# A change to a kernel

A Trainium2 kernel in raw Bass. Each change is traced through the code before it is run; then its result is given, and at the end why.

## The kernel

This version passes the check below. Parts that the changes do not touch are left out, as marked.

~~~python
import concourse.bass as bass
from concourse import mybir
from contextlib import ExitStack
def gnn_kernel(nc, x, src, dst, edge_attr, edge_type, rel_w, rel_b, w_self, b_self, ln_g, ln_b,
               w1, b1, mlp_w1, mlp_b1, mlp_w2, mlp_b2, conv_w, conv_b, q_emb, out):
    f32, i32, bf16 = mybir.dt.float32, mybir.dt.int32, mybir.dt.bfloat16
    ALU, ACT, AX = mybir.AluOpType, mybir.ActivationFunctionType, mybir.AxisListType
    N, D = x.shape
    E = src.shape[0]
    R = rel_w.shape[0]
    H = mlp_w1.shape[1]
    P, J, K = 128, 3, 2
    GN, GE = P * J, P * K
    NG = -(-N // GN)
    NPAD = NG * GN
    RING = 8
    LAST = N - (NG - 1) * GN
    EP, EC, EB = 125, E // 125, 8
    NB = EC // EB
    MC, MG = 128, 4
    MB = MG * MC
    NMB = -(-E // MB)
    EPAD = NMB * MB
# ... lines 24 to 28 left out
    PARTS = 3
# ... lines 30 to 32 left out
    with ctx:
        scope = [ctx]
        def sb(name, shape, dt=f32):
            return scope[0].enter_context(nc.sbuf_tensor(name, shape, dt))
        def sem(name):
            return ctx.enter_context(nc.semaphore(name))
        def dram(name, rows, cols, dt=f32):
            return nc.dram_tensor(name, (rows, cols), dt, kind="Internal").ap()
        msg0 = dram("msg0", E + GE, D)
        rec = dram("rec", E + GE, 4, i32)
        dst_row = dram("dst_row", 1, E + GE)
        typ16 = dram("typ16", 1, EPAD, bf16)
        bias_parts = dram("bias_parts", PARTS, 3 * D, bf16)
# ... lines 46 to 55 left out
        group_base = sb("group_base", [P, NG])
        rel_id = sb("rel_id", [PARTS * R, 4])
# ... lines 58 to 61 left out
        rec_pad = sb("rec_pad", [P, K, 4], i32)
        w_rel = sb("w_rel", [D, R * D])
        b_part = sb("b_part", [PARTS * R, D], bf16)
        w_raw = sb("w_raw", [D, D])
        w_selfT = sb("w_selfT", [D, D])
        bias16 = sb("bias16", [PARTS, 3, J, D], bf16)
        ones16 = sb("ones16", [PARTS, P], bf16)
# ... lines 69 to 80 left out
        src_n = sb("src_n", [EP, EC], i32)
        dst_n = sb("dst_n", [EP, EC], i32)
        typ_n = sb("typ_n", [EP, EC], i32)
# ... lines 84 to 87 left out
        rec_n = sb("rec_n", [EP, EC, 4], i32)
        cnt = sb("cnt", [EP, NG + 1])
        e0_row = sb("e0_row", [1, NG], i32)
        nrm = sb("nrm", [EP, EC])
        next_n = sb("next_n", [EP, 1], i32)
        next_f = sb("next_f", [EP, 1])
        size_row = sb("size_row", [1, NG + 1])
        flag_f = sb("flag_f", [1, 2])
        flag_i = sb("flag_i", [1, 1], i32)
        flag_col = sb("flag_col", [EP, 1])
        ew_n, wc_n, ws_n = ssq, dotq, nrm
        own_dst = sb("own_dst", [EP, 1])
        row_f = sb("row_f", [EP, 4])
        trash_row = sb("trash_row", [EP, 1])
        row_i = sb("row_i", [EP, 1], i32)
        src_i = sb("src_i", [EP, 1], i32)
        dst_i = sb("dst_i", [EP, 1], i32)
        nums = sb("nums", [EP, 2])
        walk_sq = sb("walk_sq", [EP, 4, EP])
        walk_rows = sb("walk_rows", [EP, 4, D])
        ones_sq, lower, same, diag_n = (walk_sq[:, q, :] for q in range(4))
        val, tot, rows_s, rows_d = (walk_rows[:, q, :] for q in range(4))
        stage_ctx = ctx.enter_context(ExitStack())
        scope[0] = stage_ctx
        CB = 11
        cmp_t = sb("cmp_t", [EP, CB, EC])
        attr = sb("attr", [EP, AR, EB * D])
        prod = sb("prod", [EP, AR, EB * D])
        prod2 = sb("prod2", [EP, AR, EB * D])
        typ_b = sb("typ_b", [EP, EC], bf16)
        src_rows = sb("src_rows", [P, 2, MC], i32)
        src_rf = sb("src_rf", [P, 2, MC])
        src_c = sb("src_c", [MC, NC], i32)
        gat = sb("gat", [MC, GRING, D])
        typ_bc = sb("typ_bc", [P, 2, MB], bf16)
        rel_1h = sb("rel_1h", [PARTS * R, 2, MB], bf16)
        xm = sb("xm", [D, 2, R, MB])
        msum = sb("msum", [MC, 2, MG, D])
        b_rep = sb("b_rep", [PARTS * R, D])
        b_rest = sb("b_rest", [PARTS * R, D])
        b_cut = sb("b_cut", [PARTS * R, PARTS, D], bf16)
        b_pick = sb("b_pick", [PARTS * R, PARTS, D])
        bias_f = sb("bias_f", [1, 3, D])
        bias_rest = sb("bias_rest", [1, 3, D])
        bias_cut = sb("bias_cut", [1, PARTS, 3, D], bf16)
        dst_pad = sb("dst_pad", [1, GE])
        stage_ctx.close()
        scope[0] = ctx
        xa = sb("xa", [P, RING, J, D])
        xb = sb("xb", [P, RING, J, D])
        rec_tab = sb("rec_tab", [P, NG, K, 4], i32)
        G = sb("G", [P, RING, K, D])
        S = sb("S", [P, RING, K, J, P])
        yT = sb("yT", [P, 4, J, D])
        r = sb("r", [P, 4, J, D])
        st6a = sb("st6a", [P, 4, J, 6])
        mva = sb("mva", [P, 4, J, 2])
        sda = sb("sda", [P, 4, J])
        rsa = sb("rsa", [P, 4, J])
        nba = sb("nba", [P, 4, J])
        st6b = sb("st6b", [P, 4, J, 6])
        mvb = sb("mvb", [P, 4, J, 2])
        sdb = sb("sdb", [P, 4, J])
        rsb = sb("rsb", [P, 4, J])
        nbb = sb("nbb", [P, 4, J])
        o = sb("o", [P, 4, J, D])
        hx = sb("hx", [P, 4, J, D])
        drel_tab = sb("drel_tab", [P, NG, K])
        ew_tab = sb("ew_tab", [P, NG, K])
        simw_tab = sb("simw_tab", [P, NG, K])
        node16 = sb("node16", [P, NG, J, 2, PARTS], bf16)
        node_tab = sb("node_tab", [P, NG, J, 2])
        dinv2_tab = sb("dinv2_tab", [P, NG, J])
        gT = sb("gT", [D, 4, K, P])
        sT = sb("sT", [P, 2, J, GE])
        xdT = sb("xdT", [D, 2, GE])
        hh = sb("hh", [H, 4, K, P])
        th = sb("th", [P, 4, K])
        ew16 = sb("ew16", [P, 4, K, PARTS + 1], bf16)
        ew_rest = sb("ew_rest", [P, 4, K])
        dst_bc = sb("dst_bc", [P, RING, GE])
        node_id = sb("node_id", [P, NG, J])
        deg_tab = sb("deg_tab", [P, NG, J, 2])
        hx_all = hx[:, :, :, :].rearrange("p a j d -> p (a j d)")
        nt_y, nt_a, nt_d = (hx_all[:, q * NG * J:(q + 1) * NG * J] for q in range(3))
        extra_deg = xb[:, :, :, :].rearrange("p a j d -> p (a j d)")[:, 0:NG * J * 2].rearrange("p (g j t) -> p g j t", j=J, t=2)
        xb_all = xb[:, :, :, :].rearrange("p a j d -> p (a j d)")
        deg_parts = xb_all[:, NG * J * 2:NG * J * (3 + PARTS)].rearrange("p (g j t) -> p g j t", j=J, t=PARTS + 1)
        fe_parts = xb_all[:, 0:NG * K * 2 * PARTS].rearrange("p (g k t h) -> p g k t h", k=K, t=2, h=PARTS)
        xe = sT[:, :, :, :].rearrange("p a j e -> p (a j e)").rearrange("p (u j d) -> p u j d", j=J, d=D)
        bank = [ctx.enter_context(nc.psum_tensor(f"bank{i}", [P, 512], f32)) for i in range(8)]
        def bj(i):
# ... lines 180 to 185 stand in the diff
            def at(self, p, g, k=None):
                return ((g + self.passes.index(p) * NG) * self.per) + (self.per if k is None else k)
        weights_in = sem("weights_in")
        edges_in = sem("edges_in")
        consts = sem("consts")
        dve_own = sem("dve_own")
        cnt_done = sem("cnt_done")
        sums_done = sem("sums_done")
        rec_done = sem("rec_done")
        roots_done = sem("roots_done")
        e0_sum = sem("e0_sum")
        wsT_done = sem("wsT_done")
        wsT_copied = sem("wsT_copied")
        e0_ready = sem("e0_ready")
        attr_in = [sem(f"attr_in{i}") for i in range(AR)]
        b_ready = sem("b_ready")
        attr_mul = sem("attr_mul")
        attr_sq = sem("attr_sq")
        sum_used = sem("sum_used")
        pads_out = sem("pads_out")
        rec_out = sem("rec_out")
        src_in = sem("src_in")
        src_pad = sem("src_pad")
        src_steps = sem("src_steps")
        typ_ready = sem("typ_ready")
        typ_out = sem("typ_out")
        typ_in = [sem(f"typ_in{i}") for i in range(2)]
        gat_in = [sem(f"gat_in{i}") for i in range(GRING)]
        gat_started = sem("gat_started")
        msg_T = sem("msg_T")
        msg_sel = sem("msg_sel")
        msg_Z = sem("msg_Z")
        msg_act = sem("msg_act")
# ... lines 219 to 225 stand in the diff
        slot_free = sem("slot_free")
        table_ready = sem("table_ready")
        bias_cut_done = sem("bias_cut_done")
        bias_out = sem("bias_out")
        bias_in = sem("bias_in")
        flag_ready = sem("flag_ready")
        flag_sum = sem("flag_sum")
        cleared = sem("cleared")
        clear_done = sem("clear_done")
        chunk_go = sem("chunk_go")
        one_own = sem("one_own")
        one_diag = sem("one_diag")
        one_bc = sem("one_bc")
        one_row = sem("one_row")
        one_idx = sem("one_idx")
        one_msg = sem("one_msg")
        one_src = sem("one_src")
        one_dst = sem("one_dst")
        one_val = sem("one_val")
        one_sum = sem("one_sum")
        one_tot = sem("one_tot")
        one_added = sem("one_added")
        one_wc = sem("one_wc")
        walk_set = sem("walk_set")
        lower_made = sem("lower_made")
        one_T = sem("one_T")
        one_Tc = sem("one_Tc")
        one_hid = sem("one_hid")
        one_hh = sem("one_hh")
        one_log = sem("one_log")
        one_th = sem("one_th")
        extra_ready = sem("extra_ready")
        xe_in = [sem(f"xe_in{i}") for i in range(4)]
        nums_out = sem("nums_out")
# ... lines 260 to 266 stand in the diff
        Tc_done = PerGroup("Tc_done", (0, 1, 2, 4))
        H_done = PerGroup("H_done", (0, 1, 4))
        sum_done = PerGroup("sum_done", (1, 4))
        base_done = PerGroup("base_done", (0,))
        gam_done = PerGroup("gam_done", (0,))
        mid_done = PerGroup("mid_done", (0,))
        diag_done = PerGroup("diag_done", (4,))
        NORM = (0, 1, 4, 6)
        bn_done = PerGroup("bn_done", NORM)
        var_done = PerGroup("var_done", NORM)
        sd_done = PerGroup("sd_done", NORM)
        rs_done = PerGroup("rs_done", NORM)
        nb_done = PerGroup("nb_done", NORM)
        bn0_done = PerGroup("bn0_done", (0,))
        var0_done = PerGroup("var0_done", (0,))
        sd0_done = PerGroup("sd0_done", (0,))
        rs0_done = PerGroup("rs0_done", (0,))
        nb0_done = PerGroup("nb0_done", (0,))
        n0_done = PerGroup("n0_done", (0,))
        o_done = PerGroup("o_done", (0, 1, 3, 4, 5, 6))
        sT_done = PerGroup("sT_done", (2, 3))
        xd_done = PerGroup("xd_done", (2,))
        xdc_done = PerGroup("xdc_done", (2,))
        hp_done = PerGroup("hp_done", (2,))
        hh_done = PerGroup("hh_done", (2,))
        ep_done = PerGroup("ep_done", (2,))
        th_done = PerGroup("th_done", (2,))
        ew_done = PerGroup("ew_done", (2,))
        cut_done = PerGroup("cut_done", (2,), 3)
        dg_done = PerGroup("dg_done", (2,))
        fm_done = PerGroup("fm_done", (3,))
        fe_done = PerGroup("fe_done", (3,))
        deg_done = PerGroup("deg_done", (2,))
# ... lines 300 to 303 left out
        def run_steps(eng, stages):
            top = NG - 1 + max(lag for lag, _ in stages)
            for s in range(top + 1):
                for lag, stage in stages:
                    if 0 <= s - lag < NG:
                        stage(s - lag, (s - lag) % RING, (s - lag) // RING)
# ... lines 310 to 315 left out
            batch(NB - 1, 0, NB // 2)
        def cut(g, size):
            return slice(g * size, (g + 1) * size) if isinstance(g, int) else bass.ds(g * size, size)
        def early(g, k):
            return isinstance(g, int) and g < k
        PASS = [dict(gather=None, a=x, b=None, out=x1),
                dict(gather=x1, a=x1, b=None, out=x2),
                dict(gather=x2, a=x2, b=None, out=None),
                dict(gather=None, a=x2, b=None, out=x2s),
                dict(gather=x2s, a=x2, b=None, out=x3),
                dict(gather=x3, a=x3, b=None, out=h1),
                dict(gather=h1, a=h1, b=x3, out=out)]
        A_PASSES = [p for p, ps in enumerate(PASS) if ps["a"] is not None]
        G_PASSES = [p for p, ps in enumerate(PASS) if ps["gather"] is not None]
        O_PASSES = [p for p, ps in enumerate(PASS) if ps["out"] is not None]
        STORE_LAG = [12, 12, None, None, 12, None, None]
# ... lines 332 to 339 stand in the diff
            tail = 16 if u == (NG - 1) % RING and (p > 0 or (isinstance(n, int) and n == NG // RING)) else 0
            return (n + A_PASSES.index(p) * uses(u, RING)) * 16 + 16 + tail
        def side_count(p, u, n):
            return (n + (0, 2, 3, 6).index(p) * uses(u, RING)) * 16 + 16
        def stored_before(p, u, n):
            return (n * 2 + u // 4 + O_PASSES.index(p) * uses(u % 4, 4)) * 16
        full, rest = LAST // J, LAST % J
        def store_of(eng, p):
            def stage(g, u, n):
                eng.wait_ge(o_done.sem, o_done.at(p, g))
                rows = flat(o, u % 4)
                if p == len(PASS) - 1 and isinstance(g, int) and g == NG - 1:
                    r0 = g * GN
                    eng.dma_start(out[r0:r0 + full * J, :].rearrange("(p j) d -> p (j d)", j=J), rows[0:full, :]).then_inc(stored[u % 4], 16)
                    eng.dma_start(out[r0 + full * J:N, :].rearrange("(p j) d -> p (j d)", j=rest),
                                  rows[full:full + 1, 0:rest * D]).then_inc(stored[u % 4], 16)
                else:
                    eng.dma_start(PASS[p]["out"][cut(g, GN), :].rearrange("(p j) d -> p (j d)", j=J), rows).then_inc(stored[u % 4], 16)
# ... lines 358 to 362 left out
        def col(table, g):
            return table[:, g, :] if isinstance(g, int) else table[:, bass.ds(g, 1), :].rearrange("p a w -> p (a w)")
        def S16(u, k):
            return S[:, u, k, :, :].rearrange("p j n -> p (j n)").bitcast(bf16)[:, 0:GN].rearrange("p (j n) -> p j n", j=J)
        def sT16(u, j):
            return sT[:, u % 2, j, :].bitcast(bf16)[:, 0:GE]
# ... lines 369 to 372 left out
        def cell(table, g, j, t=None):
            if t is None:
                return table[:, g, j:j + 1] if isinstance(g, int) else table[:, bass.ds(g, 1), j]
            return table[:, g, j, t:t + 1] if isinstance(g, int) else table[:, bass.ds(g, 1), j, t]
# ... lines 377 to 381 left out
        def flagged(eng):
            return eng.value_load(flag_i[0:1, 0:1], min_val=0, max_val=1)
# ... lines 384 to 391 left out
        def _(sp):
# ... lines 393 to 395 left out
            sp.dma_start(src_rows[NCB - 1:NCB, 1, 0:E - (NC - 1) * MC], src[(NC - 1) * MC:E].rearrange("(a e) -> a e", a=1)).then_inc(src_in, 16)
            sp.dma_start(src_n[:, :], src.rearrange("(p c) -> p c", p=EP)).then_inc(edges_in, 16)
            sp.dma_start(dst_n[:, :], dst.rearrange("(p c) -> p c", p=EP)).then_inc(edges_in, 16)
            sp.dma_start(next_n[0:EP - 1, :], dst[EC:E].rearrange("(p c) -> p c", c=EC)[:, 0:1], allow_slow_non_contiguous=True).then_inc(edges_in, 16)
            sp.dma_start(next_n[EP - 1:EP, :], dst[E - 1:E].rearrange("(p c) -> p c", c=1)).then_inc(edges_in, 16)
# ... lines 401 to 403 left out
            loads = [(w_rel[:, :].rearrange("d (r o) -> d r o", r=R), rel_w.rearrange("r d o -> d r o")),
                     (w_raw[:, :], w_self),
                     (gam[:, :], row(ln_g).to_broadcast((P, D))), (bet[:, :], row(ln_b).to_broadcast((P, D))),
                     (w1_sb[:, :], w1), (mw1[:, 0, :], mlp_w1[0:D, :]), (mw1[:, 1, :], mlp_w1[D:2 * D, :]),
                     (mb1[:, :], mlp_b1.rearrange("(n a) -> n a", a=1)), (mw2[:, :], mlp_w2),
                     (mb2[:, :], row(mlp_b2).to_broadcast((P, 1))), (cw[:, :], conv_w),
                     (qb[:, :], row(q_emb).to_broadcast((P, D)))]
            loads += [(bias_f[0:1, q, :], row(v)) for q, v in enumerate((b_self, b1, conv_b))]
            loads += [(b_rep[q * R:(q + 1) * R, :], rel_b) for q in range(PARTS)]
# ... lines 413 to 417 left out
            sp.dma_start(typ16[0:1, 0:E].rearrange("a (p c) -> (a p) c", p=EP), typ_b[:, :]).then_inc(typ_out, 16)
            sp.dma_start(typ16[0:1, E:EPAD], zero_pad[0:1, 0:(EPAD - E) // 2].bitcast(bf16)).then_inc(typ_out, 16)
            sp.dma_start(msg0[EPAD:E + GE, :].rearrange("(p k) d -> p (k d)", k=K), zero_pad[0:(E + GE - EPAD) // K, :]).then_inc(pads_out, 16)
            sp.dma_start(rec[E:E + GE, :].rearrange("(p k) d -> p (k d)", k=K),
                         rec_pad[:, :, :].rearrange("p k d -> p (k d)")).then_inc(pads_out, 16)
            sp.dma_start(dst_row[:, E:E + GE], dst_pad[:, :]).then_inc(pads_out, 16)
# ... lines 424 to 429 left out
            def attr_load(i):
# ... lines 431 to 433 left out
                for lo, hi in ((0, 112), (112, EP)):
                    sp.dma_start(attr[lo:hi, i % AR, :], attr_v[lo:hi, cut(i, EB * D)]).then_inc(attr_in[i % AR], 16)
            def type_load(b):
                if b >= 2:
                    sp.wait_ge(msg_sel, b - 1)
                sp.dma_start(typ_bc[:, b % 2, :], typ16[0:1, cut(b, MB)].to_broadcast((P, MB))).then_inc(typ_in[b % 2], 16)
            sp.wait_ge(typ_out, 32)
            type_load(0)
            type_load(1)
            for b in range(NMB):
                if 0 <= b + 2 - ATTR_AT < NB:
                    attr_load(b + 2 - ATTR_AT)
                if b + 2 < NMB:
                    type_load(b + 2)
                if b == REC_AT + 1:
                    sp.wait_ge(rec_done, 1)
# ... lines 450 to 460 stand in the diff
                with sp.Fori(0, (NPAD + P) // P // K) as i:
                    sp.dma_start(extra.rearrange("(p r) d -> p (r d)", p=P)[:, cut(i, K * D)], zero_pad[:, :]).then_inc(cleared, 16)
                sp.wait_ge(cleared, (PRE.index(p) + 1) * 16 * ((NPAD + P) // P // K))
                if p == 4:
                    for j in range(J):
                        sp.dma_start(node_num.rearrange("(g p j) t -> p j g t", p=P, j=J)[:, j], node_tab[:, :, j, :],
                                     allow_slow_non_contiguous=True).then_inc(nums_out, 16)
                    sp.wait_ge(nums_out, 16 * J)
                sp.sem_inc(clear_done, 1)
                if p == 0:
                    with sp.Fori(0, EC) as c:
                        sp.wait_ge(chunk_go, start_of(0, c))
                        sp.sem_inc(slot_free, 1)
                        sp.dma_start(rows_s, msg0[0:E, :].rearrange("(p c) d -> p (c d)", p=EP)[:, cut(c, D)]).then_inc(one_msg, 16)
                sp.wait_ge(extra_ready, PRE.index(p) + 1)
                if p == 2:
# ... lines 477 to 479 left out
            for p, ps in enumerate(PASS):
                if p in PRE:
                    with sp.If(flag > 0):
                        walk(p)
                def load_extra(g, u, n, p=p):
                    used = {0: H_done, 1: T_done, 4: T_done, 5: agg_done, 6: agg_done}[p]
                    if not early(g, 4):
                        sp.wait_ge(used.sem, used.at(p, g - 4))
                        sp.sem_inc(slot_free, 1)
                    sp.dma_start(xe[:, u % 4, :, :].rearrange("p j d -> p (j d)"),
                                 extra[cut(g, GN), :].rearrange("(p j) d -> p (j d)", j=J)).then_inc(xe_in[u % 4], 16)
                def load(g, u, n, p=p, ps=ps):
                    last = isinstance(g, int) and g == NG - 1
                    if not early(g, RING):
                        for used in FREE[p]:
                            sp.wait_ge(used.sem, used.at(p, g - RING))
# ... lines 496 to 504 stand in the diff
                        sp.dma_start(dst_bc[:, u, :], dst_row[0:1, bass.ds(e0, GE)].to_broadcast((P, GE))).then_inc(side_in[u], 16)
                    if p == 0 and last:
                        r0 = g * GN
                        sp.dma_start(flat(xa, u)[0:full, :], x[r0:r0 + full * J, :].rearrange("(p j) d -> p (j d)", j=J)).then_inc(xa_in[u], 16)
                        sp.dma_start(flat(xa, u)[full:full + 1, 0:rest * D],
                                     x[r0 + full * J:N, :].rearrange("(p j) d -> p (j d)", j=rest)).then_inc(xa_in[u], 16)
                    elif ps["a"] is not None:
                        sp.dma_start(flat(xa, u), ps["a"][cut(g, GN), :].rearrange("(p j) d -> p (j d)", j=J)).then_inc(xa_in[u], 16)
                    if ps["b"] is not None:
                        sp.dma_start(flat(xb, u), ps["b"][cut(g, GN), :].rearrange("(p j) d -> p (j d)", j=J)).then_inc(side_in[u], 16)
                stores = [(STORE_LAG[p], store_of(sp, p))] if STORE_LAG[p] is not None else []
                if p in XE_PASSES:
                    with sp.If(flag > 0):
                        run_steps(sp, stores + [(4, load_extra), (0, load)])
                    with sp.Else():
# ... lines 520 to 530 left out
        def _(pool):
# ... lines 532 to 543 left out
            nc.gpsimd.memset(ew16[:, :, :, PARTS:PARTS + 1], 1.0)
            nc.gpsimd.memset(ones16[:, :], 1.0)
            nc.gpsimd.iota(node_iota[:, :, :], pattern=[[1, J], [J, P]], base=0, channel_multiplier=0, allow_small_or_imprecise_dtypes=True)
            nc.gpsimd.iota(group_base[:, :], pattern=[[GN, NG]], base=0, channel_multiplier=0, allow_small_or_imprecise_dtypes=True)
            nc.gpsimd.iota(node_id[:, :, :], pattern=[[GN, NG], [1, J]], base=0, channel_multiplier=J, allow_small_or_imprecise_dtypes=True)
# ... lines 549 to 556 left out
            def msg_gather(n):
# ... lines 558 to 560 left out
                pool.indirect_dma_start(gat[:, n % GRING, :], None, x, bass.IndirectOffsetOnAxis(
                    ap=src_c[:, n:n + 1], axis=0)).then_inc(gat_in[n % GRING], 16)
            def attr_times_q(i):
# ... lines 564 to 566 left out
                nc.gpsimd.tensor_tensor(out=prod[:, i % AR, :].rearrange("p (c d) -> p c d", d=D),
                                        in0=attr[:, i % AR, :].rearrange("p (c d) -> p c d", d=D),
                                        in1=qb[0:EP, :].unsqueeze(1).to_broadcast((EP, EB, D)), op=ALU.mult).then_inc(attr_mul, 1)
            pool.wait_ge(weights_in, 16 * NW)
            for b in range(NMB):
# ... lines 572 to 577 left out
            def walk(p):
# ... lines 579 to 586 left out
                with pool.Fori(0, EC) as c:
                    nc.gpsimd.tensor_copy(src_i[:, :], src_n[:, cut(c, 1)])
                    nc.gpsimd.tensor_copy(dst_i[:, :], dst_n[:, cut(c, 1)]).then_inc(one_idx, 1)
                    pool.wait_ge(one_idx, chunk(p, c) + 1)
                    pool.sem_inc(gat_started, 1)
                    if p != 0:
                        pool.indirect_dma_start(rows_s, None, TABLE[p], bass.IndirectOffsetOnAxis(ap=src_i[:, 0:1], axis=0)).then_inc(one_src, 16)
                    if p == 2:
                        pool.indirect_dma_start(rows_d, None, TABLE[p], bass.IndirectOffsetOnAxis(ap=dst_i[:, 0:1], axis=0)).then_inc(one_dst, 16)
                    if p == 4:
                        pool.indirect_dma_start(nums[:, :], None, node_num, bass.IndirectOffsetOnAxis(ap=dst_i[:, 0:1], axis=0)).then_inc(one_dst, 16)
# ... lines 598 to 601 left out
                    pool.indirect_dma_start(extra, bass.IndirectOffsetOnAxis(ap=row_i[:, 0:1], axis=0), tot, None,
# ... lines 603 to 608 left out
            def base(g, u, n):
                pool.wait_ge(xa_in[u], xa_count(0, u, n))
                nc.gpsimd.tensor_tensor(out=xb[:, u, :, :], in0=xa[:, u, :, :], in1=bet[:, :].unsqueeze(1).to_broadcast((P, J, D)),
                                        op=ALU.add).then_inc(base_done.sem, 1)
            def times_gamma(g, u, n):
                pool.wait_ge(n0_done.sem, n0_done.at(0, g))
                nc.gpsimd.tensor_tensor(out=hx[:, u % 4, :, :], in0=hx[:, u % 4, :, :], in1=gam[:, :].unsqueeze(1).to_broadcast((P, J, D)),
# ... lines 616 to 623 left out
            for p, ps in enumerate(PASS):
# ... lines 625 to 629 left out
                def gather(g, u, n, p=p, ps=ps):
                    if not early(g, RING):
                        pool.wait_ge(G_USED[p].sem, G_USED[p].at(p, g - RING))
                    pool.sem_inc(gat_started, 1)
                    for k in range(K):
                        pool.indirect_dma_start(G[:, u, k, :], None, ps["gather"], bass.IndirectOffsetOnAxis(
                            ap=rec_tab[:, g, k, 0:1], axis=0)).then_inc(G_in[u], 16)
                for g in range(NG):
                    gather(g, g % RING, g // RING)
        @block.scalar
        def _(act):
# ... lines 641 to 650 left out
            def msg_store(b):
                act.wait_ge(msg_act, b + 1)
                act.dma_start(msg0[cut(b, MB), :].rearrange("(c p) d -> p c d", p=MC), msum[:, b % 2, :, :]).then_inc(msg_out[b % 2], 16)
            act.wait_ge(wsT_done, 1)
            nc.scalar.activation(w_selfT[:, :], bank[5][:, 0:D], ACT.Copy).then_inc(wsT_copied, 1)
            for b in range(NMB):
                if 0 <= b + 1 - ATTR_AT < NB:
                    square(b + 1 - ATTR_AT)
                if b == REC_AT:
# ... lines 660 to 710 left out
            def gT_copy(g, u, n):
                act.wait_ge(T_done.sem, T_done.at(2, g))
                nc.scalar.activation(flat(gT, u % 4), bank[0][:, 0:GE], ACT.Copy).then_inc(Tc_done.sem, 1)
            def xdT_copy(g, u, n):
                act.wait_ge(xd_done.sem, xd_done.at(2, g))
                nc.scalar.activation(xdT[:, u % 2, :], bank[3][:, 0:GE], ACT.Copy).then_inc(xdc_done.sem, 1)
            def gelu(g, u, n):
                act.wait_ge(hp_done.sem, hp_done.at(2, g))
                nc.scalar.activation(flat(hh, u % 4), bank[4][0:H, 0:GE], ACT.Gelu, bias=mb1[:, 0:1]).then_inc(hh_done.sem, 1)
# ... lines 720 to 745 left out
        def _(dve):
            chain = [0]
            def link(ins):
                chain[0] += 1
                ins.then_inc(dve_own, 1)
                dve.wait_ge(dve_own, chain[0])
# ... lines 752 to 763 left out
            link(nc.vector.tensor_tensor(out=rel_id[:, 2:3], in0=rel_id[:, 2:3], in1=rel_id[:, 3:4], op=ALU.subtract))
# ... lines 765 to 768 left out
            link(nc.vector.tensor_tensor(out=b_rest[:, :], in0=b_rep[:, :], in1=b_cut[:, 0, :], op=ALU.subtract))
            link(nc.vector.tensor_copy(b_cut[:, 1, :], b_rest[:, :]))
            link(nc.vector.tensor_tensor(out=b_cut[:, 2, :], in0=b_rest[:, :], in1=b_cut[:, 1, :], op=ALU.subtract))
            for t in range(PARTS):
# ... lines 773 to 777 left out
            link(nc.vector.tensor_tensor(out=bias_rest[:, :, :], in0=bias_f[:, :, :], in1=bias_cut[:, 0, :, :], op=ALU.subtract))
            link(nc.vector.tensor_copy(bias_cut[:, 1, :, :], bias_rest[:, :, :]))
            nc.vector.tensor_tensor(out=bias_cut[:, 2, :, :], in0=bias_rest[:, :, :], in1=bias_cut[:, 1, :, :], op=ALU.subtract).then_inc(bias_cut_done, 1)
# ... lines 781 to 783 left out
            def msg_masks(b):
# ... lines 785 to 788 left out
                nc.vector.tensor_scalar(rel_1h[:, b % 2, :], typ_bc[0:PARTS * R, b % 2, :], rel_id[:, 0:1], None, ALU.is_equal)
# ... lines 790 to 793 left out
            def attr_sums(i):
                dve.wait_ge(attr_sq, i + 1)
                nc.vector.tensor_reduce(out=ssq[:, cut(i, EB)], in_=prod2[:, i % AR, :].rearrange("p (c d) -> p c d", d=D), axis=AX.X, op=ALU.add)
                dve.wait_ge(attr_mul, i + 1)
                nc.vector.tensor_reduce(out=dotq[:, cut(i, EB)], in_=prod[:, i % AR, :].rearrange("p (c d) -> p c d", d=D),
                                        axis=AX.X, op=ALU.add).then_inc(sum_used, 1)
            def count_edges(b0):
                w = min(CB, NG - b0)
                link(nc.vector.tensor_tensor(out=cmp_t[:, 0:w, :], in0=dstf[:, :].unsqueeze(1).to_broadcast((EP, w, EC)),
                                             in1=group_base[0:EP, b0:b0 + w].unsqueeze(2).to_broadcast((EP, w, EC)), op=ALU.is_lt))
# ... lines 804 to 810 left out
            def read_counts():
                dve.wait_ge(e0_sum, 1)
                nc.vector.tensor_copy(e0_row[:, :], bank[4][0:1, 0:NG]).then_inc(e0_ready, 1)
                link(nc.vector.tensor_copy(size_row[:, :], bank[4][0:1, 0:NG + 1]))
                nc.vector.tensor_scalar(flag_f[:, 1:2], size_row[:, NG:NG + 1], 0.0, None, ALU.is_gt)
                link(nc.vector.tensor_scalar(size_row[:, NG:NG + 1], size_row[:, NG:NG + 1], 0.0, float(E), ALU.mult, ALU.add))
                link(nc.vector.tensor_tensor(out=cnt[0:1, 0:NG], in0=size_row[:, 1:NG + 1], in1=size_row[:, 0:NG], op=ALU.subtract))
                link(nc.vector.tensor_reduce(out=flag_f[:, 0:1], in_=cnt[0:1, 0:NG], axis=AX.X, op=ALU.max))
                link(nc.vector.tensor_scalar(flag_f[:, 0:1], flag_f[:, 0:1], float(GE), None, ALU.is_gt))
# ... lines 820 to 823 left out
            def edge_records():
# ... lines 825 to 831 left out
                link(nc.vector.tensor_scalar(dotq[:, :], dotq[:, :], qn[0:EP, 2:3], None, ALU.mult))
                nc.vector.tensor_copy(rec_n[:, :, 0], src_n[:, :])
                link(nc.vector.tensor_scalar(typf[:, :], dstf[:, :], 1.0, flag_col[:, 0:1], ALU.add, ALU.mult))
                link(nc.vector.tensor_tensor(out=typf[:, :], in0=dstf[:, :], in1=typf[:, :], op=ALU.subtract))
                nc.vector.tensor_copy(rec_n[:, :, 1].bitcast(f32), typf[:, :])
                nc.vector.tensor_tensor(out=rec_n[:, :, 2].bitcast(f32), in0=dotq[:, :], in1=nrm[:, :], op=ALU.mult).then_inc(rec_done, 1)
            count_starts = list(range(0, NG, CB))
            for b in range(NMB):
                msg_masks(b)
                if b < len(count_starts):
                    count_edges(count_starts[b])
                if b == len(count_starts):
                    count_unsorted()
                if b == len(count_starts) + 2:
                    read_counts()
                if 0 <= b - ATTR_AT < NB:
# ... lines 848 to 853 stand in the diff
            def walk(p):
                dve.wait_ge(clear_done, PRE.index(p) + 1)
                if p == 0:
                    nc.vector.memset(ones_sq, 1.0).then_inc(walk_set, 1)
                    dve.wait_ge(walk_set, 1)
                if p == 2:
                    nc.vector.memset(val, 0.0).then_inc(walk_set, 1)
                    dve.wait_ge(walk_set, 2)
                    nc.vector.memset(val[:, 1:2], 1.0).then_inc(walk_set, 1)
                    dve.wait_ge(walk_set, 3)
                with dve.Fori(0, EC) as c:
                    step = [0]
                    def then(ins):
                        step[0] += 1
                        ins.then_inc(one_own, 1)
                        dve.wait_ge(one_own, chunk(p, c) * LINKS + step[0])
                    dve.wait_ge(chunk_go, start_of(p, c))
                    then(nc.vector.tensor_copy(own_dst[:, :], dstf[:, cut(c, 1)]))
# ... lines 872 to 876 left out
                    nc.vector.tensor_tensor(out=row_f[:, 2:3], in0=own_dst[:, :], in1=trash_row[:, :], op=ALU.subtract)
# ... lines 878 to 886 left out
                        ins = nc.vector.tensor_copy(val, rows_s)
                    elif p == 2:
                        dve.wait_ge(one_th, c + 1)
                        nc.vector.tensor_scalar(ew_n[:, cut(c, 1)], th[0:EP, 0, 0:1], 0.5, 0.5, ALU.mult, ALU.add)
                        ins = nc.vector.tensor_scalar(val[:, 0:1], th[0:EP, 0, 0:1], 0.5, 0.5, ALU.mult, ALU.add)
                    else:
                        if p == 4:
                            dve.wait_ge(one_dst, (c + EC) * 16 + 16)
                            nc.vector.tensor_tensor(out=ws_n[:, cut(c, 1)], in0=rec_n[:, cut(c, 1), 2].bitcast(f32), in1=nums[:, 1:2], op=ALU.mult)
                            nc.vector.tensor_tensor(out=wc_n[:, cut(c, 1)], in0=ew_n[:, cut(c, 1)], in1=nums[:, 0:1], op=ALU.mult).then_inc(one_wc, 1)
                            dve.wait_ge(one_wc, c + 1)
                        dve.wait_ge(one_src, among((1, 2, 4, 5, 6), p, c) * 16 + 16)
                        ins = nc.vector.tensor_scalar(val, rows_s, (wc_n if p == 4 else ws_n)[:, cut(c, 1)], None, ALU.mult)
                    ins.then_inc(one_val, 1)
                    dve.wait_ge(one_sum, chunk(p, c) + 1)
                    nc.vector.tensor_copy(tot, bank[2][0:EP, 0:D]).then_inc(one_tot, 1)
# ... lines 903 to 917 stand in the diff
                        to = S16(u, k) if p == 2 else S[:, u, k, :, :]
                        w, op = (None, ALU.bypass) if weight is None else (cell(weight, g, k), ALU.mult)
                        ins = nc.vector.tensor_scalar(to, node_iota[:, :, :], cell(drel_tab, g, k), w, ALU.is_equal, op)
                    ins.then_inc(S_done.sem, 1)
                return stage
            class Norm:
                def __init__(self, p, ready, source, st, m, sdt, rst, nbt, bn, var, sd_, rs_, nb_):
                    self.p, self.ready, self.source, self.st, self.m, self.rst, self.nbt = p, ready, source, st, m, rst, nbt
                    self.sdt, self.bn_, self.var_, self.sd_, self.rs_, self.nb_ = sdt, bn, var, sd_, rs_, nb_
                def sums(self, g, u, n):
                    dve.wait_ge(self.ready.sem, self.ready.at(self.p, g))
                    for j in range(J):
                        ins = nc.vector.bn_stats(self.st[:, u % 4, j, :], self.source(u)[:, j, :])
                    ins.then_inc(self.bn_.sem, 1)
                def variance(self, g, u, n):
                    dve.wait_ge(self.bn_.sem, self.bn_.at(self.p, g))
                    dve.sem_inc(aggr_started, 1)
                    for j in range(J):
                        ins = nc.vector.bn_aggr(self.m[:, u % 4, j, :], self.st[:, u % 4, j, :])
                    ins.then_inc(self.var_.sem, 1)
                def inverse(self, g, u, n):
                    dve.wait_ge(self.sd_.sem, self.sd_.at(self.p, g))
                    nc.vector.reciprocal(self.rst[:, u % 4, :], self.sdt[:, u % 4, :]).then_inc(self.rs_.sem, 1)
                def offset(self, g, u, n):
                    dve.wait_ge(self.rs_.sem, self.rs_.at(self.p, g))
                    nc.vector.scalar_tensor_tensor(out=self.nbt[:, u % 4, :], in0=self.m[:, u % 4, :, 0], scalar=-1.0,
                                                   in1=self.rst[:, u % 4, :], op0=ALU.mult, op1=ALU.mult).then_inc(self.nb_.sem, 1)
            def norm_out(p, ready, source):
                return Norm(p, ready, source, st6b, mvb, sdb, rsb, nbb, bn_done, var_done, sd_done, rs_done, nb_done)
            walk_if_flagged(0)
# ... lines 948 to 954 stand in the diff
                    dve.wait_ge(o_done.sem, o_done.at(1, g - 4))
                nc.vector.scalar_tensor_tensor(out=flat(r, u % 4), in0=bank[2 + u % 2][:, 0:J * D], scalar=0.0,
                                               in1=flat(xa, u), op0=ALU.max, op1=ALU.add).then_inc(sum_done.sem, 1)
            walk_if_flagged(1)
            outer = norm_out(1, sum_done, r_slot)
            run_steps(dve, [(5, outer.inverse), (4, outer.variance), (3, relu_sum), (0, S_of(1, None)), (5, outer.offset), (3, outer.sums)])
            def sT_of(p, used):
                def stage(g, u, n):
                    dve.wait_ge(side_in[u], side_count(p, u, n))
                    if not early(g, 2):
                        dve.wait_ge(used.sem, used.at(p, g - 2))
                    for j in range(J):
                        ins = nc.vector.tensor_scalar(sT16(u, j) if p == 3 else sT[:, u % 2, j, :], dst_bc[:, u, :], cell(node_id, g, j), None, ALU.is_equal)
                    ins.then_inc(sT_done.sem, 1)
                return stage
            def edge_weight(g, u, n):
                dve.wait_ge(th_done.sem, th_done.at(2, g))
                nc.vector.tensor_scalar(ew16[:, u % 4, :, 0], th[:, u % 4, :], 0.5, 0.5, ALU.mult, ALU.add)
                nc.vector.tensor_scalar(col(ew_tab, g), th[:, u % 4, :], 0.5, 0.5, ALU.mult, ALU.add).then_inc(cut_done.sem, 1)
            def edge_rest(g, u, n):
                dve.wait_ge(cut_done.sem, cut_done.at(2, g, 1))
                nc.vector.tensor_tensor(out=ew_rest[:, u % 4, :], in0=col(ew_tab, g), in1=ew16[:, u % 4, :, 0], op=ALU.subtract).then_inc(cut_done.sem, 1)
            def edge_mid(g, u, n):
                dve.wait_ge(cut_done.sem, cut_done.at(2, g, 2))
                nc.vector.tensor_copy(ew16[:, u % 4, :, 1], ew_rest[:, u % 4, :]).then_inc(cut_done.sem, 1)
            def edge_low(g, u, n):
                dve.wait_ge(cut_done.sem, cut_done.at(2, g, 3))
                nc.vector.tensor_tensor(out=ew16[:, u % 4, :, 2], in0=ew_rest[:, u % 4, :], in1=ew16[:, u % 4, :, 1],
                                        op=ALU.subtract).then_inc(ew_done.sem, 1)
            def degree_copy(g, u, n):
                dve.wait_ge(dg_done.sem, dg_done.at(2, g))
                to = deg_parts[:, g, :, :] if isinstance(g, int) else deg_parts[:, bass.ds(g, 1), :, :].rearrange("p a j t -> p (a j) t")
                nc.vector.tensor_copy(to, bank[1 + u % 2][:, 0:(PARTS + 1) * J].rearrange("p (j t) -> p j t", j=J)).then_inc(deg_done.sem, 1)
# ... lines 988 to 992 left out
            nc.vector.tensor_copy(sums2[:, :, 1], parts2[:, :, PARTS])
# ... lines 994 to 1005 left out
            link(nc.vector.tensor_scalar(nt_a[:, :].bitcast(i32), nt_d[:, :].bitcast(i32), 1, None, ALU.arith_shift_right))
            link(nc.vector.tensor_scalar(nt_y[:, :].bitcast(i32), nt_a[:, :].bitcast(i32), -1.0, float(0x5f3759df), ALU.mult, ALU.add))
# ... lines 1008 to 1012 left out
            for t in range(2):
                part = [node16[:, :, :, t, h].rearrange("p g j -> p (g j)") for h in range(PARTS)]
                link(nc.vector.tensor_copy(part[0], tab2[:, :, t]))
                link(nc.vector.tensor_tensor(out=nt_y[:, :], in0=tab2[:, :, t], in1=part[0], op=ALU.subtract))
                link(nc.vector.tensor_copy(part[1], nt_y[:, :]))
                link(nc.vector.tensor_tensor(out=part[2], in0=nt_y[:, :], in1=part[1], op=ALU.subtract))
            link(nc.vector.tensor_tensor(out=dinv2_tab[:, :, :].rearrange("p g j -> p (g j)"), in0=all_dinv, in1=all_dinv, op=ALU.mult))
            dve.sem_inc(dinv_ready, 1)
            def fe_copy(g, u, n):
                dve.wait_ge(fm_done.sem, fm_done.at(3, g))
                w = K * 2 * PARTS
                nc.vector.tensor_copy(xb_all[:, cut(g, w)], bank[2 + u % 4][:, 0:w]).then_inc(fe_done.sem, 1)
# ... lines 1025 to 1028 left out
            sim_all = rec_tab[:, :, :, 2].bitcast(f32).rearrange("p g k -> p (g k)")
# ... lines 1030 to 1040 left out
            outer = norm_out(4, sum_done, lambda u: hx[:, u % 4, :, :])
            run_steps(dve, [(6, outer.inverse), (5, outer.variance), (4, x2_sum), (0, S_of(4, ew_tab)), (6, outer.offset), (4, outer.sums)])
# ... lines 1043 to 1046 left out
            outer = norm_out(6, agg_done, lambda u: bj(u % 4))
            run_steps(dve, [(4, outer.inverse), (3, outer.sums), (0, S_of(6, simw_tab)), (4, outer.offset), (3, outer.variance)])
        @block.tensor
        def _(pe):
# ... lines 1051 to 1075 left out
            for b in range(NMB):
# ... lines 1077 to 1084 left out
            msg_sums(NMB - 1)
            pe.wait_ge(wsT_copied, 1)
            pe.wait_ge(e0_ready, 1)
# ... lines 1088 to 1195 left out
            def dst_rows(g, u, n):
# ... lines 1197 to 1200 left out
                for j in range(J):
                    ins = nc.tensor.matmul(bank[3][:, 0:GE], xa[:, u, j, :], sT[:, u % 2, j, :], start=(j == 0), stop=(j == J - 1))
                ins.then_inc(xd_done.sem, 1)
            def hidden(g, u, n):
# ... lines 1205 to 1208 left out
                nc.tensor.matmul(bank[4][0:H, 0:GE], mw1[:, 0, :], flat(gT, u % 4), start=True, stop=False)
                nc.tensor.matmul(bank[4][0:H, 0:GE].rearrange("h (k p) -> h k p", k=K), mw1[:, 1, :],
# ... lines 1211 to 1218 left out
            def degree_sums(g, u, n):
# ... lines 1220 to 1222 left out
                for j in range(J):
                    for k in range(K):
                        w = PARTS + 1
                        ins = nc.tensor.matmul(bank[1 + u % 2][:, w * j:w * (j + 1)], S16(u, k)[:, j, :], ew16[:, u % 4, k, :], start=(k == 0), stop=(k == K - 1))
# ... lines 1227 to 1231 left out
            def look_up(g, u, n):
# ... lines 1233 to 1235 left out
                for k in range(K):
                    for j in range(J):
                        w = 2 * PARTS
                        tab = (node16[:, g, j, :, :].rearrange("p t h -> p (t h)") if isinstance(g, int)
                               else node16[:, bass.ds(g, 1), j, :, :].rearrange("p a t h -> p (a t h)"))
# ... lines 1241 to 1276 left out
~~~

## The check

Each version is built for the chip and then run in the instruction-level simulator with its race detector on. The run must end, and the outputs must be finite and agree with the reference within bounds. A version can fail by a data race, a semaphore race, a deadlock, NaN or inf, wrong values, a read of memory that it has not written, or a refusal by the build. The simulator fills memory that was never written with NaN and refuses most reads of bytes that still belong to an earlier tile.

## Change 1, to the kernel above

~~~diff
--- before.py
+++ after.py
@@ -180,6 +180,7 @@
             return bank[i][:, 0:J * D].rearrange("p (j d) -> p j d", j=J)
         ATTR_AT = NG // CB + 4
         REC_AT = ATTR_AT + NB
+        REC_STEP = -(-NG // (NMB - REC_AT - 2))
         class PerGroup:
             def __init__(self, name, passes, per=1):
                 self.sem, self.passes, self.per = sem(name), passes, per
@@ -219,7 +220,7 @@
         msg_out = [sem(f"msg_out{i}") for i in range(2)]
         xa_in = [sem(f"xa_in{i}") for i in range(RING)]
         side_in = [sem(f"side_in{i}") for i in range(RING)]
-        rec_in = [sem(f"rec_in{i}") for i in range(RING)]
+        rec_in = sem("rec_in")
         G_in = [sem(f"G_in{i}") for i in range(RING)]
         stored = [sem(f"stored{i}") for i in range(4)]
         aggr_started = sem("aggr_started")
@@ -260,7 +261,6 @@
         deg_in = sem("deg_in")
         deg_all = sem("deg_all")
         ALLP = (0, 1, 2, 4, 5, 6)
-        drel_done = PerGroup("drel_done", (0,))
         S_done = PerGroup("S_done", ALLP)
         agg_done = PerGroup("agg_done", (5, 6))
         T_done = PerGroup("T_done", (0, 1, 2, 4))
@@ -332,8 +332,6 @@
         G_USED = {1: T_done, 2: T_done, 4: T_done, 5: agg_done, 6: agg_done}
         DROW_PASSES = [2, 3]
         FREE = {0: (base_done, H_done), 1: (sum_done,), 2: (xd_done,), 3: (sT_done, o_done), 4: (sum_done,), 5: (agg_done,), 6: (agg_done,)}
-        def rec_count(p, u, n):
-            return n * 16 + 16
         def G_count(p, u, n):
             return (n + G_PASSES.index(p) * uses(u, RING)) * 16 * K + 16 * K
         def xa_count(p, u, n):
@@ -450,11 +448,16 @@
                     sp.dma_start(rec[0:E, :].rearrange("(p c) d -> p (c d)", p=EP),
                                  rec_n[:, :, :].rearrange("p c d -> p (c d)")).then_inc(rec_out, 16)
                     sp.dma_start(dst_row[0, 0:E].rearrange("(p c) -> p c", p=EP), typf[:, :]).then_inc(rec_out, 16)
+                    sp.wait_ge(pads_out, 48)
+                    sp.wait_ge(e0_ready, 1)
+                    sp.wait_ge(rec_out, 32)
+                for g in range((b - REC_AT - 2) * REC_STEP, min((b - REC_AT - 1) * REC_STEP, NG)):
+                    if g >= 0:
+                        e0 = sp.value_load(e0_row[0:1, g:g + 1], min_val=0, max_val=E)
+                        sp.dma_start(rec_tab[:, g, :, :].rearrange("p k f -> p (k f)"),
+                                     rec[bass.ds(e0, GE), :].rearrange("(p k) f -> p (k f)", k=K)).then_inc(rec_in, 16)
             for q in range(2):
                 sp.wait_ge(msg_out[q], 16 * ((NMB - q + 1) // 2))
-            sp.wait_ge(rec_out, 32)
-            sp.wait_ge(pads_out, 48)
-            sp.wait_ge(e0_ready, 1)
             sp.wait_ge(flag_ready, 1)
             flag = flagged(sp)
             def walk(p):
@@ -496,9 +499,6 @@
                             sp.sem_inc(slot_free, 1)
                     if p == 0 or p in DROW_PASSES:
                         e0 = sp.value_load(e0_row[0:1, cut(g, 1)], min_val=0, max_val=E)
-                    if p == 0:
-                        sp.dma_start(rec_tab[:, cut(g, 1), :, :].rearrange("p a k f -> p (a k f)"),
-                                     rec[bass.ds(e0, GE), :].rearrange("(p k) f -> p (k f)", k=K)).then_inc(rec_in[u], 16)
                     if p == 0:
                         sp.dma_start(flat(G, u), msg0[bass.ds(e0, GE), :].rearrange("(p k) d -> p (k d)", k=K)).then_inc(side_in[u], 16)
                     if p in DROW_PASSES:
@@ -848,6 +848,9 @@
                     attr_sums(b - ATTR_AT)
                 if b == REC_AT:
                     edge_records()
+            dve.wait_ge(rec_in, 16 * NG)
+            link(nc.vector.tensor_tensor(out=drel_tab[:, :, :], in0=rec_tab[:, :, :, 1].bitcast(f32),
+                                         in1=group_base[:, :].unsqueeze(2).to_broadcast((P, NG, K)), op=ALU.subtract))
             dve.wait_ge(flag_ready, 1)
             flag = flagged(dve)
             LINKS = 6
@@ -903,15 +906,8 @@
             def walk_if_flagged(p):
                 with dve.If(flag > 0):
                     walk(p)
-            def drel_of(g, u, n):
-                dve.wait_ge(rec_in[u], rec_count(0, u, n))
-                rel = rec_tab[:, cut(g, 1), :, 1].bitcast(f32).rearrange("p a k -> p (a k)")
-                nc.vector.tensor_scalar(col(drel_tab, g), rel, group_base[:, cut(g, 1)],
-                                        None, ALU.subtract).then_inc(drel_done.sem, 1)
             def S_of(p, weight):
                 def stage(g, u, n):
-                    if p == 0:
-                        dve.wait_ge(drel_done.sem, drel_done.at(0, g))
                     if p == 5 and not early(g, RING):
                         dve.wait_ge(agg_done.sem, agg_done.at(5, g - RING))
                     for k in range(K):
@@ -948,7 +944,7 @@
             inner = Norm(0, H_done, lambda u: bj(2 + u % 4), st6a, mva, sda, rsa, nba, bn0_done, var0_done, sd0_done, rs0_done, nb0_done)
             outer = norm_out(0, mid_done, r_slot)
             run_steps(dve, [(5, inner.inverse), (9, outer.inverse), (4, inner.sums), (8, outer.sums), (1, S_of(0, None)), (5, inner.offset),
-                            (9, outer.offset), (4, inner.variance), (8, outer.variance), (0, drel_of)])
+                            (9, outer.offset), (4, inner.variance), (8, outer.variance)])
             def relu_sum(g, u, n):
                 dve.wait_ge(H_done.sem, H_done.at(1, g))
                 if not early(g, 4):
~~~

### Trace

1. The hunks in order:
 - `REC_STEP = -(-NG // (NMB - REC_AT - 2))` is a new constant.
 - The list `rec_in` (8 semaphores) becomes one semaphore.
 - `drel_done` goes.
 - `rec_count` goes.
 - SP waits `pads_out`, `e0_ready` and `rec_out` inside the message loop, then loads `rec_tab` there. The same three waits after the loop go.
 - The pass 0 load of `rec_tab` goes.
 - DVE waits `rec_in` at 16 * NG and writes all of `drel_tab` in one instruction.
 - `drel_of` goes, with the `drel_done` wait in `S_of(0)`.
 - The pass 0 step list loses `(0, drel_of)`.

2. Sizes. `activation(w_selfT[:, :], bank[5][:, 0:D], ...)` pairs D partitions with 128, so D = 128. N and E are not printed. E must be a multiple of 1000, `E+GE-EPAD` must not be negative, and `rest` must be nonzero. N = 50000 and E = 25000 fit all of these and serve as a working assumption. Then NG = 131, EC = 200, NB = 25, NMB = 49, ATTR_AT = 11 + 4 = 15, REC_AT = 40. The divisor is 49 - 42 = 7, so REC_STEP = 19.

3. Do the loads cover every group once? At b = 41 the range is `(-19, 0)` and `if g >= 0` skips it. At b = 42 it is 0..18, at b = 45 it is 57..75, at b = 48 it is 114..130, cut by `min(..., NG)`. That is 131 loads, so `rec_in` ends at 2096 = 16 * 131. One semaphore with many DMAs in flight is dangerous for an intermediate wait, as the Trainium skill's DMA page warns, but the only wait is for the total, which requires every engine's increment.

4. Can SP block for ever at b = 41? `rec_done` comes from DVE at b = 40. That needs type block 40, issued by SP at b = 38. `read_counts` runs at DVE b = 12 + 2 = 14, so `e0_ready` is raised before `rec_done`. `pads_out` counts three DMAs, 48, all issued before the loop. No cycle appears.

5. Are `rec` and `e0_row` ready when read? The two stores to `rec` and `dst_row` give 32, and `sp.wait_ge(rec_out, 32)` precedes the first `rec_tab` load. The tail rows of `rec` are covered by `pads_out` at 48. `value_load` follows `e0_ready`. These orders hold.

6. Operands of the new DVE instruction: `rec_tab[:, :, :, 1].bitcast(f32)` is [128, NG, 2] and `group_base` broadcasts to the same shape. Both are in SBUF from partition 0 and the output is f32. Field 1 was written through a f32 bitcast in `edge_records`. `link` waits for completion before `S_of(0)` reads `drel_tab`, so removing `drel_done` loses no data dependence between those two.

7. Memory is the remaining question. `stage_ctx.close()` frees the staging tensors, then `xa`, `xb`, `rec_tab` and the rest take the same bytes. Is any staging tensor live under `rec_tab` at b = 42? From the common base, `xa` and `xb` take 8*3*128*4 = 12288 each, so `rec_tab` is at [24576, 28768). `cmp_t` takes 11*200*4 = 8800, then `attr`, `prod`, `prod2` take 4096*AR each. With AR of 2, 3 or 4 the bytes fall within those three. The last reader of `prod` and `prod2` is `attr_sums`, which waits `attr_sq` and `attr_mul`, and these cover the reads of `attr` too; DVE reaches `rec_done` after its linked uses of the sums. The early load lands on dead bytes.

8. Does the early DVE write of `drel_tab` also land on dead bytes? Before it come `rec_tab` (to 28768), `G` 8192 (to 36960), `S` 24576 (to 61536), `yT` and `r` 12288 (to 73824), small statistics 1056 (to about 74900), `o` and `hx` 12288 (to about 87200). `drel_tab` is about [87168, 88216). On the staging side with AR = 3 and a gather ring of 8: `prod2` ends at 45664, `typ_b`, `src_rows`, `src_rf`, `src_c` at about 48900, `gat` at about 53000, `typ_bc` and `rel_1h` at about 57100, then `xm` takes 4096*R and `msum` 4096. With R = 8, `xm` is about [57100, 89900) and holds `drel_tab`'s bytes. With R = 4, `msum` ends at about 77600 and the bytes meet only the tail of `dst_pad`, whose DMA is finished. AR and the ring are in left-out lines; R is an input's shape, `rel_w.shape[0]`.

9. What orders the end of the message phase before that write? Formerly `drel_of` waited `rec_in[u]`, issued by SP only after `sp.wait_ge(msg_out[q], ...)` for both q, so PE, ACT and the message stores had finished. Now SP issues the last records at b = 48 before those waits; its last `type_load(48)` waited only `msg_sel` at 47. DVE leaves its loop right after `msg_masks(48)`, while PE still has `msg_sums(NMB - 1)` after its own loop and ACT still has the last `msum` work and store. `rec_in`, `flag_ready` and DVE's own `link` chain say nothing about PE or ACT. The Trainium skill's overview states that engines run in parallel and are ordered only through semaphores.

10. `S_of(0, None)` lost the same guard. At s = 1, 2, 3 it writes S slots 0, 1, 2 with no wait, 3072 bytes each, [36960, 46176). At s = 4 `inner.sums` stands before `S_of` and waits `H_done`, which belongs to pass 0. With AR = 3, these slots meet only `prod2` and `typ_b`, which is harmless. With AR = 4, `xm` or `msum` reaches `drel_tab` from R = 4 up.

11. Later readers of `rec_tab`: the pool gathers begin in pass 1 on tables stored from pass 0 results, which depend on S and so on DVE's `rec_in` wait. Nothing new is exposed there.

12. Weighing: counts, coverage, shapes and progress hold. The one substantial fault is the lost order between the end of the message phase (PE reading `xm` and `rel_1h`, ACT using `msum`) and DVE's early writes to `drel_tab` and S in reused SBUF. Most plausible sets of AR and R put live bytes there; AR = 3 with a small R escapes. The forecast is a data race, with real doubt because those constants are not printed.

Verdict before the run: it fails with a data race (chance of passing: 42 in 100).

### Result

The version failed with a data race.

~~~text
RaceCondition: Single-core race (core 0)
WRITE(drel_tab) without proper synchronization with prior op READ(xm) which is PE instruction #2276, but this WRITE is only synchronized with PE instructions through #2269.
Prior Instruction I-52898 :  PE Matmult out=[dt.float32@bank3_set:[[512, 128], [1, 128]]] in=[dt.float32@w_rel_set+640:[[1280, 128], [1, 128]], dt.float32@xm_set+7680:[[10240, 128], [1, 128]]] start_tensor_calc=False stop_tensor_calc=False tile_size=(128, 128) tile_position=(0, 0) 
Current Instruction I-35790 : DVE TensorTensor wait:S[rec_in]>=2096 out=[dt.float32@drel_tab_set:[[262, 128], [1, 262]]] in=[dt.float32@rec_tab_set+1:[[1048, 128], [4, 262]], dt.float32@group_base_set:[[131, 128], [1, 131], [0, 2]]] op=AluOpType.subtract  update:S[dve_own]++1
~~~

## Trying a fix

Step 9 found it: the DVE write of `drel_tab`, behind `rec_in` >= 2096 alone, meets PE's read of `xm` by #2276, while only PE through #2269 is ordered. DVE itself can supply the lost wait on both `msg_out` totals; placed there, it also covers step 10's S writes.

~~~diff
--- before.py
+++ after.py
@@ -849,4 +849,6 @@
                 if b == REC_AT:
                     edge_records()
+            for q in range(2):
+                dve.wait_ge(msg_out[q], 16 * ((NMB - q + 1) // 2))
             dve.wait_ge(rec_in, 16 * NG)
             link(nc.vector.tensor_tensor(out=drel_tab[:, :, :], in0=rec_tab[:, :, :, 1].bitcast(f32),
~~~

The full `msg_out` totals stand behind every message store, hence behind `msg_act` and likely the PE sums that feed it, so the reads of `xm` and `msum` end before DVE reuses their bytes. SP used the same counts and still does. All masks are issued before the wait, so no cycle is expected. The remaining risk is another staging reader in left-out lines, formerly ordered through SP; the early record loads keep their place. Chance of passing: 88 in 100.

The patched version passed the check.

The run confirms that waiting in DVE for both `msg_out` totals closes the race; the patched version was not run on a chip. That PE's sums feed `msg_act` rests, as the try says, on left-out lines. The patch cures the fault. It gives up DVE's write of `drel_tab` ahead of the last message stores; the early record loads stay. The cover for step 10's S writes was not tested alone.

## Why change 1 failed

`stage_ctx.close()` gives staging bytes to tensors declared later, so every message-phase access to those bytes must end before they are written again.

Before the change, `drel_of` waited on `rec_in[u]`, whose loads SP issued only after `sp.wait_ge(msg_out[q], ...)`.

The result on a chip could be wrong: the Trainium skill's overview page calls unsynchronised access to the same memory a real hazard. A late matmul would multiply by values of `drel_tab`. How often the timing allows it was not run.

The trace in hindsight. The forecast was right. Step 9 decided it: `rec_in` no longer implies that PE has finished; step 8 supplied the overlap.

The strides settle R: 10240 = 2 * R * 512 and 1280 = R * 128 give R = 10, a value step 8 did not try. They also fit NG = 131. Offset 7680 = 5120 + 5 * 512 is buffer 1, an odd block; under the assumed NMB = 49 that is likely block 47, before the last one step 9 stressed. E stays unprinted.

Step 10 is false in "these slots meet only `prod2` and `typ_b`": by its own layout `typ_b` ends at 46064, so slots up to 46176 also reach the start of `src_rows`.

In the patched version these S writes follow the `msg_out` waits in DVE's program order, so they are guarded again. Whether `src_rows` still has a reader at that point rests on left-out lines.

AR, the gather ring and E were assumptions in steps 2, 7, 8 and 10.

To carry over. When a load moves ahead of waits that ended a phase, check whether tensors written on its semaphore reuse that phase's freed bytes, and whether the remaining waits together cover every engine and DMA that may still read or write them.
